# A change to a kernel

A Trainium2 kernel in raw Bass. Each change is traced through the code before it is run; then its result is given, and at the end why.

## The inputs

From the reference program:

~~~python
kernel_name = 'mk_macaron_d1_jaxref_r4_499d14'
~~~

The reference program's inputs, by name, type and shape:

~~~text
L0_attn_x: float32 [16, 512, 256]
L0_attn_norm_w: float32 [256]
L0_attn_norm_b: float32 [256]
L0_attn_Win: float32 [256, 1024]
L0_attn_conv_w: float32 [512, 1, 4]
L0_attn_conv_b: float32 [512]
L0_attn_dt_w: float32 [512, 512]
L0_attn_dt_b: float32 [512]
L0_attn_A_log: float32 [512, 64]
L0_attn_D: float32 [512]
L0_attn_Bp: float32 [512, 64]
L0_attn_Cp: float32 [512, 64]
L0_attn_Wout: float32 [512, 256]
L0_ffn_kernel: float32 [256, 256]
L0_ffn_bias: float32 [256]
L0_ffn_a: float32 [256, 16]
L0_ffn_b: float32 [16, 256]
~~~

## The kernel

This version passes the check below. Parts that the changes do not touch are left out, as marked.

~~~python
from contextlib import ExitStack
import concourse.bass as bass
from concourse import mybir
P = 128
NB, T, DM = 16, 512, 256
DI, DS, DC = 512, 64, 4
RANK = 16
EPS = 1e-5
QMAX = 7.0
# ... lines 10 to 15 stand in the diff
HALF = GN // 2
START = 48
DAR, HR = 2, 4
PAIR = NJ // 2
fp32 = mybir.dt.float32
# ... lines 21 to 27 stand in the diff
        "norm 1": (2, 3, 4, 8), "norm c": (16, 19, 21, 24), "norm 2": (33, 39, 40, 44), "norm 3": (47, 51, 52, 55),
        "turn 1": (18, 21), "x1": (27, 32), "turn c": (35, 37), "out": (42, 46), "turn 3": (58, 60)}
DVES = {"norm 1": (4,), "norm c": (21,), "norm 2": (40,), "norm 3": (52,), "soft": (30, 35, 42, 49)}
POOLS = {"dt": (30, 35, 42, 49), "r": (44,)}
PES = {"xs": (0, 2, 10, 12), "conv": (4, 7, 14, 17), "B": (20,), "C": (23,), "dt": (26, 31, 38, 45), "z": (29, 36, 43, 50),
       "turn u": (34, 41, 48, 53), "y": (6, 11), "turn 1": (16, 19), "ffn 1": (22, 28), "turn c": (33, 35), "ffn c": (37, 42),
       "turn 3": (56, 58)}
PARTS = {"conv": 2, "B": 2, "C": 2, "dt": 2}
LATER = {"y": ((6, 9), (11, 13)), "ffn 1": ((22, 25), (28, 30)), "ffn c": ((37, 40), (42, 44))}
EL = P * T
def at(n):
    return START + n
# ... lines 40 to 45 left out
def tools(nc, ctx, counters=None):
    def sb(name, shape, dt=fp32):
        return ctx.enter_context(nc.sbuf_tensor(name, shape, dt))
    def pb(name, shape, dt=fp32):
        return ctx.enter_context(nc.psum_tensor(name, shape, dt))
    def sem(name):
        s = ctx.enter_context(nc.semaphore(name))
        if counters is not None:
            counters.append(s)
        return s
    return sb, pb, sem
# ... lines 57 to 63 stand in the diff
    k_row, k_col, k_ab, k_one, k_expA, k_d = sem("k_row"), sem("k_col"), sem("k_ab"), sem("k_one"), sem("k_expA"), sem("k_d")
    with nc.Block() as block:
        @block.sync
# ... lines 67 to 75 stand in the diff
            for dst, src in ((c["Win"][:, :, 0:DI], w["Win"][:, 0:DI].rearrange("(k p) m -> p k m", p=P)),
                             (c["dt_w"][:, :, :], w["dt_w"].rearrange("(k p) m -> p k m", p=P)),
# ... lines 78 to 92 stand in the diff
            pool.wait_ge(k_id, 1)
            nc.gpsimd.affine_select(out=c["ident"][:, :], in_=c["ident"][:, :], compare_op=ALU.not_equal, fill=1.0,
# ... lines 95 to 101 stand in the diff
        def _(pe):
            pe.wait_ge(k_id, 2)
            pe.wait_ge(k_chain, 1)
            nc.tensor.matmul(pm[0:1, 0:P], mx[:, :], c["ident"][:, :], start=True, stop=True).then_inc(k_row, 1)
# ... lines 106 to 112 stand in the diff
        @block.vector
        def _(dve):
            n = [0]
            def link(ins):
                n[0] += 1
                ins.then_inc(k_chain, 1)
                dve.wait_ge(k_chain, n[0])
            nc.vector.memset(one[:, :], 1.0).then_inc(k_one, 1)
            dve.wait_ge(k_abs, 1)
            link(nc.vector.reduce_max(mx[:, :], wabs[:, :, :].rearrange("p k f -> p (k f)"), AX.X))
            dve.wait_ge(k_row, 1)
            link(nc.vector.reduce_max(mx1[:, :], pm[0:1, 0:P], AX.X))
            dve.wait_ge(k_col, 1)
            link(nc.vector.tensor_scalar(sc[:, 0:1], pm[:, P:P + 1], 1.0 / QMAX, None, ALU.mult))
            link(nc.vector.reciprocal(sc[:, 1:2], sc[:, 0:1]))
            link(nc.vector.tensor_scalar(sc[:, 2:3], sc[:, 0:1], 0.5, None, ALU.mult))
            link(nc.vector.tensor_scalar(wq[:, :, :], wk[:, :, :], sc[:, 1:2], ROUND, ALU.mult, ALU.add))
            link(nc.vector.tensor_scalar(wabs[:, :, :], wq[:, :, :], ROUND, QMAX, ALU.subtract, ALU.min))
            link(nc.vector.tensor_scalar(wq[:, :, :], wabs[:, :, :], -8.0, sc[:, 2:3], ALU.max, ALU.mult))
# ... lines 132 to 138 stand in the diff
            link(nc.vector.tensor_scalar(c["negA"][:, :, :], c["negA"][:, :, :], -1.0, None, ALU.mult))
            dve.wait_ge(k_id, 2)
# ... lines 141 to 146 stand in the diff
    act.wait_ge(root, at(seq))
    for j in range(NJ):
        last = nc.scalar.activation(junk[:, j, :], x[:, j, :], ACT.Copy, scale=-1.0 / DM, accum_out=mean[:, j:j + 1])
    last.then_inc(tag, 1)
def squares_of(nc, act, tag, x, junk, mean, var, seq):
    act.wait_ge(tag, at(2 * seq + 1))
    for j in range(NJ):
        last = nc.scalar.activation(junk[:, j, :], x[:, j, :], ACT.Square, bias=mean[:, j:j + 1], accum_out=var[:, j:j + 1])
    last.then_inc(tag, 1)
def root_of(nc, act, tag, root, var, sd, seq):
    act.wait_ge(tag, at(2 * seq + 2))
    nc.scalar.activation(sd[:, :], var[:, :], ACT.Sqrt, scale=1.0 / DM, bias=EPS).then_inc(root, 1)
def invert(nc, dve, root, flip, sd, rs, seq):
    dve.wait_ge(root, at(seq + 1))
    nc.vector.reciprocal(rs[:, :], sd[:, :]).then_inc(flip, 1)
def shift_of(nc, pool, flip, mean, rs, bias, seq):
    pool.wait_ge(flip, at(2 * seq + 1))
    nc.gpsimd.tensor_tensor(bias[:, :], mean[:, :], rs[:, :], ALU.mult).then_inc(flip, 1)
def normalize(nc, act, flip, x, out, rs, bias, done, seq):
    act.wait_ge(flip, at(2 * seq + 2))
    for j in range(NJ):
        last = nc.scalar.activation(out[:, j, :], x[:, j, :], ACT.Identity, scale=rs[:, j:j + 1], bias=bias[:, j:j + 1])
    last.then_inc(done, 1)
def layers(nc, sb, pb, sem, counters, c, dram):
    X, X1, XA = sb("X", [P, NJ, DM]), sb("X1", [P, NJ, DM]), sb("XA", [P, NJ, DM])
    X2 = sb("X2", [P, NJ, DM])
    XN, XNT = sb("XN", [P, NJ, DM]), sb("XNT", [P, KM, T])
    junk = sb("junk", [P, NJ, DM], mybir.dt.bfloat16)
    norms = sb("norms", [P, 4, 5, NJ])
    norm1, norm2, norm3, normc = ([norms[:, i, what, :] for what in range(5)] for i in range(4))
    hT, U = sb("hT", [P, KM, T]), sb("U", [P, KI, T])
    xs = sb("xs", [P, 2, DC - 1 + T])
# ... lines 179 to 187 stand in the diff
    Y = [pb(f"Y{k}", [P, T]) for k in range(2)]
    pUB = pb("pUB", [P, 2, 2 * T])
    pP = pb("pP", [P, T])
    pA = pb("pA", [P, 2, DM])
    x_in, x1_done, r_done, r_st, h_out = sem("x_in"), sem("x1_done"), sem("r_done"), sem("r_st"), sem("h_out")
    (ln1, root1, flip1, n1), (ln2, root2, flip2, n2), (ln3, root3, flip3, n3), (lnc, rootc, flipc, nc_done) = (
        [sem(f"{what}{i}") for what in ("ln", "root", "flip", "n")] for i in ("1", "2", "3", "c"))
    t1, t1_out, ffn1, t2 = sem("t1"), sem("t1_out"), sem("ffn1"), sem("t2")
# ... lines 196 to 198 left out
    xs_out, conv, u_done, z_done, b_out, c_out, ut_out = (sem(n) for n in ("xs_out", "conv", "u_done", "z_done", "b_out", "c_out", "ut_out"))
    abs_done, relu_done, exp_done, ln_done, one_done = sem("abs_done"), sem("relu_done"), sem("exp_done"), sem("ln_done"), sem("one_done")
    soft1, soft2, dt_done, du_done = sem("soft1"), sem("soft2"), sem("dt_done"), sem("du_done")
    z_st, c_st, dt_st, ut_st = [sem(f"z_st{i}") for i in range(2)], sem("c_st"), sem("dt_st"), sem("ut_st")
    z_in, du_in = [sem(f"z_in{i}") for i in range(2)], [sem(f"du_in{k}") for k in range(KI)]
    d_in, c_in = [sem(f"d_in{i}") for i in range(2)], [sem(f"c_in{i}") for i in range(2)]
    u_kept, pe_go, d_blank, d_st = sem("u_kept"), sem("pe_go"), sem("d_blank"), sem("d_st")
    decay, forced, state_done, times_c, summed, skip, gated = (sem(n) for n in ("decay", "forced", "state_done", "times_c", "summed", "skip", "gated"))
    def tile_of(d, b, k):
        return dram[d][bass.ds(b, 1), k * P + 1:(k + 1) * P + 1, :].rearrange("o p t -> p (o t)")
    def tokens_of(d, b):
        return dram[d][bass.ds(b, 1)].rearrange("o (j p) d -> p (o j) d", p=P)
    def ffns(b):
        return min(b + 2, NB) if isinstance(b, int) else b + 2
    def steps(engine, step):
# ... lines 214 to 216 left out
        with engine.Fori(1, NB - 2) as b:
            step(b, True, True, True, True)
        step(NB - 2, True, True, True, False)
        step(NB - 1, True, True, False, False)
        step(NB, False, True, False, False)
    begin(nc, counters)
    with nc.Block() as block:
        @block.sync
        def _(sp):
# ... lines 226 to 253 stand in the diff
                sp.wait_ge(z_done, at(KI * q + m + 1))
# ... lines 255 to 261 stand in the diff
            def step(b, scan, close, proj, ffn):
                c_, q, a = b - 1, b + 1, b + 2
                when = SPS
                for n in range(GN):
                    seq = n // 2
                    if close and n == 0:
                        sp.wait_ge(o_st, at(16 * c_))
                    if proj and n == 0:
                        sp.wait_ge(d_blank, at(16 * (DS // 2) * (q + 1)))
                    if ffn and n in when["load x"]:
                        sp.wait_ge(x1_done, at(2 * a))
                        sp.dma_start(X[:, :, :], tokens_of("x", a)).then_inc(x_in, 16)
                    if scan and n % 2 == 0 and seq < 2 * NBLK - 1:
                        load_block(b, seq + 1, GN * b + n)
                    if scan and n in (4, 5):
                        load_du(b, n - 2)
                    if close and n in when["load r"]:
                        sp.wait_ge(r_st, at(16 * c_ + 16))
                        sp.dma_start(X2[:, :, :], tokens_of("r", c_)).then_inc(r_in, 16)
                    if ffn and n % 2 == 0:
                        sp.dma_start(dram["diag"][bass.ds(a, 1), (seq + 1) * EL:(seq + 2) * EL].rearrange("o (p f) -> p (o f)", p=P),
                                     blank[:, :]).then_inc(d_blank, 16)
                    if proj and n in when["store z"]:
                        store_z(q, when["store z"].index(n))
                    if scan and n in when["load z"]:
                        load_z(b, when["load z"].index(n))
                    if close and n in when["store out"]:
# ... lines 289 to 298 stand in the diff
                        store_u(q, when["store u"].index(n))
                    if ffn and n in when["store r"]:
                        sp.wait_ge(r_done, at(a + 1))
                        sp.dma_start(tokens_of("r", a), X1[:, :, :]).then_inc(r_st, 16)
                    if proj and n in (GN - 4, GN - 3):
# ... lines 304 to 310 stand in the diff
            sp.wait_ge(o_st, at(16 * NB))
        @block.scalar
        def _(act):
            def take_xs(q, m):
                act.wait_ge(mm_x, at(KI * q + m + 1))
                act.wait_ge(conv, at(KI * q + m - 1))
                nc.scalar.activation(xs[:, m % 2, DC - 1:], pP[:, :], ACT.Copy).then_inc(xs_out, 1)
            def silu_u(q, m):
# ... lines 319 to 321 left out
                act.wait_ge(skip, at(KI * q - 2))
                act.wait_ge(u_kept, at(2 * q))
                nc.scalar.activation(U[:, m, :], pP[:, :], ACT.Silu, bias=c["conv_b"][:, m:m + 1]).then_inc(u_done, 1)
# ... lines 325 to 328 left out
            def softplus(q, m):
# ... lines 330 to 334 left out
                nc.scalar.activation(absv[:, :], v, ACT.Abs, bias=c["dt_b"][:, m:m + 1]).then_inc(abs_done, 1)
                nc.scalar.activation(relu[:, :], v, ACT.Relu, bias=c["dt_b"][:, m:m + 1]).then_inc(relu_done, 1)
            def logarithm(q, m):
                n = KI * q + m
                act.wait_ge(abs_done, at(n + 1))
                nc.scalar.activation(absv[:, :], absv[:, :], ACT.Exp, scale=-1.0).then_inc(exp_done, 1)
                act.wait_ge(exp_done, at(n + 1))
                nc.scalar.activation(lnv[:, :], absv[:, :], ACT.Ln, bias=1.0).then_inc(ln_done, 1)
                nc.scalar.activation(ev1[:, :], absv[:, :], ACT.Copy, bias=1.0).then_inc(one_done, 1)
# ... lines 344 to 346 left out
                nc.scalar.activation(uto[:, :], pP[:, :], ACT.Copy).then_inc(ut_out, 1)
            def step(b, scan, close, proj, ffn):
                c_, q, a = b - 1, b + 1, b + 2
                when = ACTS
                for n in range(GN):
                    blk, k = n % HALF // 2, 2 * (n // HALF) + n % 2
                    if scan:
                        if blk == 0:
# ... lines 355 to 362 stand in the diff
                        act.wait_ge(u_done, at(KI * q + m + 1))
                        act.wait_ge(skip, at(KI * q))
                        nc.scalar.activation(U2[:, m % 2, :], U[:, m, :], ACT.Copy).then_inc(u_kept, 1)
                    if proj and n in when["xs"]:
                        take_xs(q, when["xs"].index(n))
                    if proj and n in when["u"]:
                        silu_u(q, when["u"].index(n))
                    if close and n in when["x2"]:
# ... lines 371 to 373 left out
                    if close and n == when["norm c"][0]:
# ... lines 375 to 377 left out
                    if close and n == when["norm c"][1]:
                        squares_of(nc, act, lnc, X2, junk, normc[0], normc[1], c_)
                    if close and n == when["norm c"][2]:
                        root_of(nc, act, lnc, rootc, normc[1], normc[2], c_)
                    if close and n == when["norm c"][3]:
# ... lines 383 to 385 left out
                    if close and n in when["turn c"]:
# ... lines 387 to 389 left out
                    if proj and n in when["z"]:
                        silu_z(q, when["z"].index(n))
                    if close and n in when["out"]:
# ... lines 393 to 395 left out
                    if ffn and n == when["norm 1"][0]:
# ... lines 397 to 399 left out
                    if ffn and n == when["norm 1"][1]:
                        squares_of(nc, act, ln1, X, junk, norm1[0], norm1[1], a)
                    if ffn and n == when["norm 1"][2]:
                        root_of(nc, act, ln1, root1, norm1[1], norm1[2], a)
                    if ffn and n == when["norm 1"][3]:
                        act.wait_ge(t2, at(2 * a))
                        normalize(nc, act, flip1, X, XN, norm1[3], norm1[4], n1, a)
                    if proj and n in when["B"]:
                        act.wait_ge(mm_b, at(q + 1))
                        act.wait_ge(d_st, at(16 * 2 * NJ * q))
# ... lines 410 to 416 stand in the diff
                    if proj and n in when["log"]:
                        logarithm(q, when["log"].index(n))
                    if proj and n in when["turn u"]:
                        turned(q, when["turn u"].index(n))
                    if ffn and n in when["turn 1"]:
                        i = when["turn 1"].index(n)
                        act.wait_ge(t1, at(2 * a + i + 1))
                        nc.scalar.activation(XNT[:, :, i * PAIR * P:(i + 1) * PAIR * P], pA[:, :, :], ACT.Copy).then_inc(t1_out, 1)
                    if ffn and n in when["x1"]:
# ... lines 426 to 429 left out
                    if ffn and n == when["norm 2"][0]:
# ... lines 431 to 433 left out
                    if ffn and n == when["norm 2"][1]:
                        squares_of(nc, act, ln2, X1, junk, norm2[0], norm2[1], a)
                    if ffn and n == when["norm 2"][2]:
                        root_of(nc, act, ln2, root2, norm2[1], norm2[2], a)
                    if ffn and n == when["norm 2"][3]:
                        act.wait_ge(r_done, at(a))
                        normalize(nc, act, flip2, X1, XA, norm2[3], norm2[4], n2, a)
                    if ffn and n == when["norm 3"][0]:
# ... lines 442 to 444 left out
                    if ffn and n == when["norm 3"][1]:
                        squares_of(nc, act, ln3, XA, junk, norm3[0], norm3[1], a)
                    if ffn and n == when["norm 3"][2]:
                        root_of(nc, act, ln3, root3, norm3[1], norm3[2], a)
                    if ffn and n == when["norm 3"][3]:
# ... lines 450 to 452 left out
                    if ffn and n in when["turn 3"]:
                        i = when["turn 3"].index(n)
                        act.wait_ge(t2, at(2 * a + i + 1))
                        for k_ in range(KM):
                            last = nc.scalar.activation(hT[:, k_, i * PAIR * P:(i + 1) * PAIR * P], pA[:, k_, :], ACT.Identity,
                                                        scale=c["norm_w"][:, k_:k_ + 1], bias=c["norm_b"][:, k_:k_ + 1])
                        last.then_inc(h_out, 1)
# ... lines 460 to 462 left out
        def _(dve):
            def gate(b, k):
                dve.wait_ge(summed, at(GN * b + HALF * (k // 2) + HALF))
                dve.wait_ge(z_in[k % 2], at(16 * (2 * b + k // 2 + 1)))
                dve.wait_ge(y_mm, at(2 * b))
                nc.vector.tensor_tensor(YG[:, k, :], Y[k % 2][:, :], ZL[:, k % 2, :], ALU.mult).then_inc(gated, 1)
            def step(b, scan, close, proj, ffn):
                c_, q, a = b - 1, b + 1, b + 2
                when = DVES
                for n in range(GN):
                    if close and n == 2:
                        gate(c_, 2)
                        gate(c_, 3)
                    if scan and n == HALF + 2:
                        gate(b, 0)
                        gate(b, 1)
                    if scan:
                        u = GN * b + n
                        for i in range(2):
                            if i == 0:
                                dve.wait_ge(decay, at(u + 1))
                                dve.wait_ge(summed, at(u + 1 - HR))
                            dve.wait_ge(forced, at(2 * u + i + 1))
                            for j in range(2):
                                last = nc.vector.tensor_tensor_scan(H[:, n % HR, 2 * i + j, :], dA[:, n % DAR, 2 * i + j, :],
                                                                    pUB[:, i, :].rearrange("p (t s) -> p s t", s=2)[:, j, :], 0.0,
                                                                    ALU.mult, ALU.add)
                            last.then_inc(state_done, 1)
                    if close and n in when["norm c"]:
                        invert(nc, dve, rootc, flipc, normc[2], normc[3], c_)
                    if proj and n in when["soft"]:
                        m = KI * q + when["soft"].index(n)
                        dve.wait_ge(one_done, at(m + 1))
                        nc.vector.scalar_tensor_tensor(out=ev1[:, :], in0=ev1[:, :], scalar=-1.0, in1=absv[:, :],
                                                       op0=ALU.add, op1=ALU.subtract).then_inc(soft1, 1)
                    if ffn and n in when["norm 1"]:
                        invert(nc, dve, root1, flip1, norm1[2], norm1[3], a)
                    if ffn and n in when["norm 2"]:
                        invert(nc, dve, root2, flip2, norm2[2], norm2[3], a)
                    if ffn and n in when["norm 3"]:
                        invert(nc, dve, root3, flip3, norm3[2], norm3[3], a)
            nc.vector.memset(xs[:, :, 0:DC - 1], 0.0).then_inc(zero, 1)
# ... lines 505 to 507 left out
        @block.gpsimd
        def _(pool):
            def step(b, scan, close, proj, ffn):
                c_, q, a = b - 1, b + 1, b + 2
                when, turns = POOLS, DVES
                for n in range(GN):
                    blk, h = n % HALF // 2, H[:, n % HR]
                    if scan:
                        if n % 2 == 0:
# ... lines 517 to 523 stand in the diff
                        shift_of(nc, pool, flip1, norm1[0], norm1[3], norm1[4], a)
                    if ffn and n in turns["norm 2"]:
                        shift_of(nc, pool, flip2, norm2[0], norm2[3], norm2[4], a)
                    if ffn and n in turns["norm 3"]:
                        shift_of(nc, pool, flip3, norm3[0], norm3[3], norm3[4], a)
                    if proj and n in when["dt"]:
                        m = when["dt"].index(n)
                        s = KI * q + m
                        pool.wait_ge(soft1, at(s + 1))
                        pool.wait_ge(ln_done, at(s + 1))
# ... lines 534 to 540 stand in the diff
                        nc.gpsimd.tensor_tensor(duo[:, :], dto[:, :], U[:, m, :], ALU.mult).then_inc(du_done, 1)
                    if ffn and n in when["r"]:
                        pool.wait_ge(n2, at(a + 1))
                        nc.gpsimd.tensor_tensor(X1[:, :, :], X1[:, :, :], XA[:, :, :], ALU.add).then_inc(r_done, 1)
            steps(pool, step)
        @block.tensor
        def _(pe):
            def project(q, m, col, done):
                for k in range(KM):
                    last = nc.tensor.matmul(pP[:, :], c["Win"][:, k, col + m * P:col + (m + 1) * P], hT[:, k, :],
                                            start=(k == 0), stop=(k == KM - 1))
                last.then_inc(done, 1)
            def convolve(q, m, part):
                for j in (2 * part, 2 * part + 1):
                    last = nc.tensor.matmul(pP[:, :], c["taps"][:, m, j, :], xs[:, m % 2, j:j + T], start=(j == 0), stop=(j == DC - 1))
                if part:
                    last.then_inc(conv, 1)
            def project_u(out, weight, lo, width, part, done):
                for k in (2 * part, 2 * part + 1):
                    last = nc.tensor.matmul(out, weight[:, k, lo:lo + width], U[:, k, :], start=(k == 0), stop=(k == KI - 1))
                if part:
                    last.then_inc(done, 1)
            def columns(x, j):
                return x.rearrange("p (t j) -> p j t", j=NJ)[:, j]
            def turn_b(part):
                for j in (2 * part, 2 * part + 1):
                    for k in range(KI):
                        last = nc.tensor.matmul(pP[:, j * DS:(j + 1) * DS], columns(U[:, k, :], j), c["bc_w"][:, k, 0:DS],
                                                start=(k == 0), stop=(k == KI - 1))
                if part:
                    last.then_inc(mm_b, 1)
            def turn_u():
                for j in range(NJ):
                    last = nc.tensor.matmul(pP[:, j * P:(j + 1) * P], columns(duo[:, :], j), c["ident"][:, :], is_transpose=True,
                                            start=True, stop=True)
                last.then_inc(mm_ut, 1)
            def force(b, n, i):
                blk, k, u = n % HALF // 2, 2 * (n // HALF) + n % 2, GN * b + n
                if i == 0 and blk == 0:
                    pe.wait_ge(du_in[k], at(32 * b + 32))
                if i == 0 and n % 2 == 0:
                    pe.wait_ge(d_in[blk % 2], at(16 * (b * NBLK + n // 4 + 1)))
# ... lines 583 to 595 stand in the diff
                k = 2 * (n // HALF) + n % 2
                pe.wait_ge(u_done, at(KI * b + k + 1))
# ... lines 598 to 619 stand in the diff
                        last = nc.tensor.transpose(pA[:, k, j * P:(j + 1) * P], XN[:, i * PAIR + j, k * P:(k + 1) * P], c["ident"][:, :])
                last.then_inc(done, 1)
            def keep(j, x, i):
                return nc.tensor.matmul(pA[:, j, :], c["ident"][:, :], x[:, i * PAIR + j, :], start=False, stop=True)
            def feed_forward(i, x, j, done):
                lo = (i * PAIR + j) * P
                nc.tensor.matmul(pA[:, j, :], c["ones"][:, :], c["bias"][:, :], start=True, stop=False)
                for k in range(KM):
                    nc.tensor.matmul(pA[:, j, :], XNT[:, k, lo:lo + P], c["Wf"][:, k, :], start=False, stop=False)
                last = keep(j, x, i)
                if j:
                    last.then_inc(done, 1)
            def give_back(i, j):
                for k in range(KI):
                    nc.tensor.matmul(pA[:, j, :], YG[:, k, (i * PAIR + j) * P:(i * PAIR + j + 1) * P], c["Wout"][:, k, :],
                                     start=(k == 0), stop=False)
                last = keep(j, X2, i)
                if j:
                    last.then_inc(y_mm, 1)
            def other(b, n, close, proj, ffn):
                c_, q, a = b - 1, b + 1, b + 2
                for m in range(KI):
                    if proj and n == PES["xs"][m]:
# ... lines 643 to 646 left out
                        pe.wait_ge(u_done, at(KI * q + (2 if m >= 2 else 0)))
                        project(q, m, 0, mm_x)
                    for part in range(2):
                        if proj and n == PES["conv"][m] + part:
                            pe.wait_ge(xs_out, at(KI * q + m // 2 * 2 + 2))
                            pe.wait_ge(u_done, at(KI * q + m))
                            convolve(q, m, part)
                        if proj and n == PES["dt"][m] + part:
                            pe.wait_ge(c_out, at(q + 1))
                            pe.wait_ge(z_done, at(KI * q + m))
                            project_u(pP[:, :], c["dt_w"], m * P, P, part, mm_dt)
                    if proj and n == PES["z"][m]:
                        pe.wait_ge(relu_done, at(KI * q + m + 1))
                        pe.wait_ge(ut_out, at(KI * q + m))
                        project(q, m, DI, mm_z)
                    if proj and n == PES["turn u"][m]:
# ... lines 663 to 666 left out
                for part in range(2):
                    if proj and n == PES["B"][0] + part:
                        pe.wait_ge(u_done, at(KI * q + KI))
                        turn_b(part)
                    if proj and n == PES["C"][0] + part:
                        pe.wait_ge(b_out, at(q + 1))
                        project_u(pP[0:DS, :], c["bc_w"], DS, DS, part, mm_c)
                for i in range(PAIR):
                    for j in range(PAIR):
                        if close and n == LATER["y"][i][j]:
                            pe.wait_ge(gated, at(KI * c_ + KI))
# ... lines 678 to 681 left out
                        if ffn and n == LATER["ffn 1"][i][j]:
# ... lines 683 to 686 left out
                        if close and n == LATER["ffn c"][i][j]:
# ... lines 688 to 691 left out
                    if ffn and n == PES["turn 1"][i]:
# ... lines 693 to 697 left out
                    if close and n == PES["turn c"][i]:
# ... lines 699 to 703 left out
                    if ffn and n == PES["turn 3"][i]:
                        pe.wait_ge(n3, at(a + 1))
                        pe.wait_ge(x1_done, at(2 * a + 2))
                        pe.wait_ge(o_done, at(2 * a - 4))
                        pe.wait_ge(h_out, at(2 * a + i))
                        transpose(i, t2)
            def step(b, scan, close, proj, ffn):
                for n in range(GN):
                    if scan and n + 1 < GN:
# ... lines 713 to 745 stand in the diff
            constants(nc, *tools(nc, own), w, c)
        with ExitStack() as own:
            counters = []
            sb, pb, sem = tools(nc, own, counters)
            layers(nc, sb, pb, sem, counters, c, dram)
def kernel(**inputs):
    import numpy as np
    import concourse.bacc as bacc
    from concourse.bass_utils import run_bass_kernel_spmd
    given = {n.split("_", 2)[2] if not n.endswith("kernel") else "kernel": np.asarray(a) for n, a in inputs.items()}
    given["aT"] = given.pop("a").T
    nc = bacc.Bacc("TRN2", target_bir_lowering=False, num_devices=1)
    arrays, w = {}, {}
    for n, a in given.items():
        arrays["in_" + n] = np.ascontiguousarray(a)
        w[n] = nc.dram_tensor("in_" + n, a.shape, mybir.dt.from_np(a.dtype), kind="ExternalInput").ap()
    out = nc.dram_tensor("out", (NB, T, DM), fp32, kind="ExternalOutput").ap()
# ... lines 763 to 765 left out
~~~

## The check

Each version is built for the chip and then run in the instruction-level simulator with its race detector on. The run must end, and the outputs must be finite and agree with the reference within bounds. A version can fail by a data race, a semaphore race, a deadlock, NaN or inf, wrong values, a read of memory that it has not written, or a refusal by the build. The simulator fills memory that was never written with NaN and refuses most reads of bytes that still belong to an earlier tile.

## Change 1, to the kernel above

~~~diff
--- before.py
+++ after.py
@@ -10,6 +10,7 @@
 ROUND = 12582912.0
 KM, KI, NJ = DM // P, DI // P, T // P
 HP = P // 2
+QP = P // 4
 GS = 4
 NBLK = DS // GS
 GN = NBLK * KI
@@ -21,7 +22,7 @@
 ALU = mybir.AluOpType
 ACT = mybir.ActivationFunctionType
 AX = mybir.AxisListType
-SPS = {"load x": (0,), "load r": (2,), "store B": (25,), "store C": (28,), "store dt": (33, 38, 45, 52), "store z": (33, 40, 47, 54),
+SPS = {"load x": (0,), "load r": (2,), "store B": (25, 25, 25, 25, 25, 25, 25, 25), "store C": (28,), "store dt": (33, 38, 45, 52), "store z": (33, 40, 47, 54),
        "store u": (37, 44, 51, 57), "load z": (28, 29, 36, 37), "store out": (49,), "store r": (50,)}
 ACTS = {"xs": (2, 4, 12, 14), "u": (7, 10, 17, 20), "B": (23,), "C": (26,), "dt": (29, 34, 41, 48), "log": (30, 35, 42, 49),
         "z": (31, 38, 45, 52), "turn u": (36, 43, 50, 56), "keep u": (57, 59), "x2": (11, 15),
@@ -57,7 +58,7 @@
 def constants(nc, sb, pb, sem, w, c):
     wk, aT, lb = sb("wk", [P, KM, DM]), sb("aT", [RANK, DM]), sb("lb", [RANK, DM])
     wabs, wq = sb("wabs", [P, KM, DM]), sb("wq", [P, KM, DM])
-    mx, mx1, one, sc, alog = sb("mx", [P, 1]), sb("mx1", [1, 1]), sb("one", [1, P]), sb("sc", [P, 4]), sb("alog", [P, KI, DS])
+    mx, mx1, one, sc, alog = sb("mx", [P, 1]), sb("mx1", [1, 1]), sb("one", [1, P]), sb("sc", [P, 4]), sb("alog", [P, 2 * KI, DS // 2])
     biasr = sb("biasr", [1, DM])
     pm, pab = pb("pm", [P, 512]), pb("pab", [P, KM, DM])
     k_small, k_big, k_id, k_abs, k_chain = sem("k_small"), sem("k_big"), sem("k_id"), sem("k_abs"), sem("k_chain")
@@ -67,9 +68,11 @@
         def _(sp):
             small = [(wk[:, :, :], w["kernel"].rearrange("(k p) f -> p k f", p=P)), (aT[:, :], w["aT"]), (lb[:, :], w["b"]),
                      (biasr[:, :], w["bias"].rearrange("(o f) -> o f", o=1)),
-                     (alog[:, :, :], w["A_log"].rearrange("(k p) s -> p k s", p=P)),
                      (c["conv_w"][:, :, :], w["conv_w"].rearrange("(k p) o j -> p k (o j)", p=P))]
             small += [(c[n][:, :], w[n].rearrange("(k p) -> p k", p=P)) for n in ("conv_b", "dt_b", "D", "norm_w", "norm_b")]
+            rates = w["A_log"].rearrange("(q r i) (b p t) -> r p q i b t", q=2 * KI, r=2, b=NBLK, p=2)
+            small += [(alog[(2 * r + par) * QP:(2 * r + par + 1) * QP, q, :].rearrange("p (b t) -> p b t", t=2), rates[r, par, q])
+                      for r in range(2) for par in range(2) for q in range(2 * KI)]
             with nc.allow_non_contiguous_dma(reason="a few KiB, once"):
                 for dst, src in small:
                     sp.dma_start(dst, src).then_inc(k_small, 16)
@@ -78,15 +81,14 @@
                              (c["bc_w"][:, :, 0:DS], w["Bp"].rearrange("(k p) m -> p k m", p=P)),
                              (c["bc_w"][:, :, DS:2 * DS], w["Cp"].rearrange("(k p) m -> p k m", p=P))):
                 sp.dma_start(dst, src).then_inc(k_big, 16)
-            for k in range(KI):
-                for r in range(2):
-                    tile, side = k // 2 * 2 + r, k % 2 * HP
-                    ch = k * P + r * HP
-                    sp.dma_start(c["Win"][:, :, DI + tile * P + side:DI + tile * P + side + HP],
-                                 w["Win"][:, DI + ch:DI + ch + HP].rearrange("(k p) m -> p k m", p=P)).then_inc(k_big, 16)
-                    sp.dma_start(c["Wout"][side:side + HP, tile, :], w["Wout"][ch:ch + HP, :]).then_inc(k_big, 16)
-            sp.wait_ge(k_big, (4 + 4 * KI) * 16)
-            sp.wait_ge(k_small, 11 * 16)
+            for tile in range(KI):
+                for q in range(4):
+                    side, ch = q * QP, tile // 2 * 2 * P + q * HP + tile % 2 * QP
+                    sp.dma_start(c["Win"][:, :, DI + tile * P + side:DI + tile * P + side + QP],
+                                 w["Win"][:, DI + ch:DI + ch + QP].rearrange("(k p) m -> p k m", p=P)).then_inc(k_big, 16)
+                    sp.dma_start(c["Wout"][side:side + QP, tile, :], w["Wout"][ch:ch + QP, :]).then_inc(k_big, 16)
+            sp.wait_ge(k_big, (4 + 8 * KI) * 16)
+            sp.wait_ge(k_small, (10 + 8 * KI) * 16)
         @block.gpsimd
         def _(pool):
             nc.gpsimd.memset(c["ident"][:, :], 0.0).then_inc(k_id, 1)
@@ -95,7 +97,7 @@
                                     base=0, pattern=[[-1, P]], channel_multiplier=1).then_inc(k_id, 1)
         @block.scalar
         def _(act):
-            act.wait_ge(k_small, 11 * 16)
+            act.wait_ge(k_small, (10 + 8 * KI) * 16)
             nc.scalar.activation(wabs[:, :, :], wk[:, :, :], ACT.Abs).then_inc(k_abs, 1)
             nc.scalar.activation(c["negA"][:, :, :], alog[:, :, :], ACT.Exp).then_inc(k_expA, 1)
         @block.tensor
@@ -106,7 +108,7 @@
             pe.wait_ge(k_one, 1)
             pe.wait_ge(k_chain, 2)
             nc.tensor.matmul(pm[:, P:P + 1], one[:, :], mx1[:, :], start=True, stop=True).then_inc(k_col, 1)
-            pe.wait_ge(k_small, 11 * 16)
+            pe.wait_ge(k_small, (10 + 8 * KI) * 16)
             for k in range(KM):
                 nc.tensor.matmul(pab[:, k, :], aT[:, k * P:(k + 1) * P], lb[:, :], start=(k == 0), stop=(k == KM - 1),
                                  skip_group_check=True).then_inc(k_ab, 1)
@@ -132,7 +134,7 @@
             dve.wait_ge(k_ab, KM)
             link(nc.vector.scalar_tensor_tensor(out=c["Wf"][:, :, :], in0=pab[:, :, :], scalar=0.5, in1=wq[:, :, :],
                                                 op0=ALU.mult, op1=ALU.add))
-            dve.wait_ge(k_small, 11 * 16)
+            dve.wait_ge(k_small, (10 + 8 * KI) * 16)
             link(nc.vector.tensor_scalar(c["bias"][:, :], biasr[:, :], 0.5, None, ALU.mult))
             link(nc.vector.tensor_copy(c["ones"][:, :], one[:, :]))
             dve.wait_ge(k_expA, 1)
@@ -141,6 +143,9 @@
             for k in range(KI):
                 for j in range(DC):
                     nc.vector.tensor_scalar(c["taps"][:, k, j, :], c["ident"][:, :], c["conv_w"][:, k, j:j + 1], None, ALU.mult).then_inc(k_d, 1)
+            link(nc.vector.tensor_tensor(c["sel"][:, :], c["ident"][:, 0:QP], c["ident"][:, QP:2 * QP], ALU.add))
+            for part in (2, 3):
+                link(nc.vector.tensor_tensor(c["sel"][:, :], c["sel"][:, :], c["ident"][:, part * QP:(part + 1) * QP], ALU.add))
             for k in range(KI):
                 nc.vector.tensor_scalar(c["diagD"][:, k, :], c["ident"][:, :], c["D"][:, k:k + 1], None, ALU.mult).then_inc(k_d, 1)
 def mean_of(nc, act, tag, root, x, junk, mean, seq):
@@ -179,9 +184,9 @@
     zo, Co = sb("zo", [P, 2, T]), sb("Co", [DS, T])
     absv, lnv, ev1, relu = (sb(n, [P, T]) for n in ("absv", "lnv", "ev1", "relu"))
     dto, duo, uto = sb("dto", [P, T]), sb("duo", [P, T]), sb("uto", [P, T])
-    DT, UT, ZL = sb("DT", [P, KI, T]), sb("UT", [P, KI, T]), sb("ZL", [P, 2, T])
+    DT, UT, ZL = sb("DT", [P, KI, 2, T]), sb("UT", [P, KI, T]), sb("ZL", [P, 2, T])
     U2 = sb("U2", [P, 2, T])
-    Bd, Cb = sb("Bd", [P, 2, 2, T]), sb("Cb", [P, 2, GS, T])
+    Bd, Cb = sb("Bd", [P, 2, NJ, HP, GS]), sb("Cb", [P, 2, 2, T])
     BT, blank = sb("BT", [P, NJ, DS]), sb("blank", [P, T])
     dA, H = sb("dA", [P, DAR, GS, T]), sb("H", [P, HR, GS, T])
     YG = sb("YG", [P, KI, T])
@@ -226,28 +231,29 @@
             def load_block(b, seq, units):
                 blk = seq % NBLK
                 sp.wait_ge(forced, at(2 * units))
-                diag = dram["diag"][bass.ds(b, 1), (2 * blk + 1) * EL:(2 * blk + 3) * EL].rearrange("o (i p f) -> p (o i) f", p=P, f=T)
-                sp.dma_start(Bd[:, seq % 2], diag).then_inc(d_in[seq % 2], 16)
+                diag = dram["diag"][bass.ds(b, 1), (2 * blk + 1) * EL:(2 * blk + 3) * EL].rearrange("o (p f) -> p (o f)", p=P)
+                sp.dma_start(Bd[:, seq % 2].rearrange("p j t s -> p (j t s)"), diag).then_inc(d_in[seq % 2], 16)
                 sp.wait_ge(times_c, at(2 * units))
-                rows = dram["c"][bass.ds(b, 1), GS * blk + 1:GS * (blk + 1) + 1, :].rearrange("o s t -> o (s t)")
-                sp.dma_start(Cb[:, seq % 2].rearrange("p s t -> p (s t)"), rows.to_broadcast([P, GS * T])).then_inc(c_in[seq % 2], 16)
-            def store_diagonals(q):
+                rows = dram["c"][bass.ds(b, 1), 2 * GS * blk + 1:2 * GS * (blk + 1) + 1, :].rearrange("o (p s) t -> p (o s t)", p=4)
+                rows = rows.unsqueeze(1).to_broadcast([4, QP, 2 * T])
+                sp.dma_start(Cb[:, seq % 2].rearrange("p s t -> p (s t)"), rows).then_inc(c_in[seq % 2], 16)
+            def store_diagonals(q, part):
                 sp.wait_ge(b_out, at(q + 1))
-                with nc.allow_non_contiguous_dma(reason="pairs of numbers on diagonals"):
-                    for j in range(NJ):
-                        for r in range(2):
-                            lo = EL + r * HP * T + j * P
-                            spot = dram["diag"][bass.ds(q, 1), lo:lo + DS // 2 * EL].rearrange("o (i x) -> (o i) x", x=EL)
-                            spot = spot[:, 0:HP * (T + 2)].rearrange("i (p x) -> p i x", x=T + 2)[:, :, 0:2]
-                            sp.dma_start(spot, BT[r * HP:r * HP + HP, j, :].rearrange("p (i s) -> p i s", s=2)).then_inc(d_st, 16)
+                j, r = part // 2, part % 2
+                with nc.allow_non_contiguous_dma(reason="four numbers each on diagonals"):
+                    lo = EL + r * HP * 2 * T + j * HP * GS
+                    spot = dram["diag"][bass.ds(q, 1), lo:lo + NBLK * 2 * EL].rearrange("o (i x) -> (o i) x", x=2 * EL)
+                    spot = spot[:, 0:HP * (2 * T + GS)].rearrange("i (p x) -> p i x", x=2 * T + GS)[:, :, 0:GS]
+                    sp.dma_start(spot, BT[r * HP:r * HP + HP, j, :].rearrange("p (i s) -> p i s", s=GS)).then_inc(d_st, 16)
             def load_z(b, k):
                 sp.wait_ge(gated, at(KI * b + k - 1))
                 sp.wait_ge(z_st[k % 2], at(16 * (2 * b + k // 2 + 1)))
                 sp.dma_start(ZL[:, k % 2, :], tile_of("z", b, k)).then_inc(z_in[k % 2], 16)
             def load_du(b, k):
                 sp.wait_ge(decay, at(GN * (b - 1) + HALF * (k // 2) + HALF - 1 + k % 2))
-                sp.wait_ge(dt_st, at(16 * (KI * b + k + 1)))
-                sp.dma_start(DT[:, k, :], tile_of("dt", b, k)).then_inc(du_in[k], 16)
+                sp.wait_ge(dt_st, at(32 * (KI * b + k + 1)))
+                rows = dram["dt"][bass.ds(b, 1), 2 * k * P + 1:2 * (k + 1) * P + 1, :].rearrange("o (h p) t -> p (o h) t", p=P)
+                sp.dma_start(DT[:, k], rows).then_inc(du_in[k], 16)
                 sp.wait_ge(ut_st, at(16 * (KI * b + k + 1)))
                 sp.dma_start(UT[:, k, :], tile_of("ut", b, k)).then_inc(du_in[k], 16)
             def store_z(q, m):
@@ -255,7 +261,9 @@
                 sp.dma_start(tile_of("z", q, m), zo[:, m % 2, :]).then_inc(z_st[m % 2], 16)
             def store_dt(q, m):
                 sp.wait_ge(dt_done, at(KI * q + m + 1))
-                sp.dma_start(tile_of("dt", q, m), dto[:, :]).then_inc(dt_st, 16)
+                rows = dram["dt"][bass.ds(q, 1), 2 * m * P + 1:2 * (m + 1) * P + 1, :].rearrange("o (x p i) t -> p (o x) i t", p=2, i=QP)
+                for par in range(2):
+                    sp.dma_start(rows[par], dto[:, :]).then_inc(dt_st, 16)
             def store_u(q, m):
                 sp.wait_ge(ut_out, at(KI * q + m + 1))
                 sp.dma_start(tile_of("ut", q, m), uto[:, :]).then_inc(ut_st, 16)
@@ -289,10 +297,12 @@
                         sp.wait_ge(o_done, at(2 * c_ + 2))
                         sp.dma_start(tokens_of("out", c_), X2[:, :, :]).then_inc(o_st, 16)
                     if proj and n in when["store B"]:
-                        store_diagonals(q)
+                        [store_diagonals(q, x) for x in range(8)]
                     if proj and n in when["store C"]:
                         sp.wait_ge(c_out, at(q + 1))
-                        sp.dma_start(dram["c"][bass.ds(q, 1), 1:DS + 1, :].rearrange("o p t -> p (o t)"), Co[:, :]).then_inc(c_st, 16)
+                        rows = dram["c"][bass.ds(q, 1), 1:2 * DS + 1, :].rearrange("o (g r s) t -> r (o g) s t", r=2, s=GS)
+                        for r in range(2):
+                            sp.dma_start(rows[r], Co[:, :]).then_inc(c_st, 16)
                     if proj and n in when["store dt"]:
                         store_dt(q, when["store dt"].index(n))
                     if proj and n in when["store u"]:
@@ -304,7 +314,7 @@
                         load_du(q, n - GN + 4)
                     if proj and n == GN - 2:
                         sp.wait_ge(d_st, at(16 * 2 * NJ * (q + 1)))
-                        sp.wait_ge(c_st, at(16 * q + 16))
+                        sp.wait_ge(c_st, at(32 * q + 32))
                         load_block(q, 0, GN * q - 2)
             sp.wait_ge(zero, at(2))
             steps(sp, step)
@@ -355,8 +365,8 @@
                             act.wait_ge(du_in[k], at(32 * b + 32))
                         act.wait_ge(state_done, at(2 * (GN * b + n + 1 - DAR)))
                         for j in range(GS):
-                            last = nc.scalar.activation(dA[:, n % DAR, j, :], DT[:, k, :], ACT.Exp,
-                                                        scale=c["negA"][:, k, GS * blk + j:GS * blk + j + 1])
+                            last = nc.scalar.activation(dA[:, n % DAR, j, :], DT[:, k, j // 2, :], ACT.Exp,
+                                                        scale=c["negA"][:, 2 * k + j // 2, 2 * blk + j % 2:2 * blk + j % 2 + 1])
                         last.then_inc(decay, 1)
                     if proj and n in when["keep u"]:
                         m = 2 + when["keep u"].index(n)
@@ -410,7 +420,7 @@
                         nc.scalar.activation(BT[:, :, :].rearrange("p j s -> p (j s)"), pP[:, 0:NJ * DS], ACT.Copy).then_inc(b_out, 1)
                     if proj and n in when["C"]:
                         act.wait_ge(mm_c, at(q + 1))
-                        act.wait_ge(c_st, at(16 * q))
+                        act.wait_ge(c_st, at(32 * q))
                         nc.scalar.activation(Co[:, :], pP[0:DS, :], ACT.Copy).then_inc(c_out, 1)
                     if proj and n in when["dt"]:
                         softplus(q, when["dt"].index(n))
@@ -517,7 +527,7 @@
                             pool.wait_ge(c_in[blk % 2], at(16 * (b * NBLK + n // 4 + 1)))
                         for j in range(0, GS, 2):
                             pool.wait_ge(state_done, at(2 * (GN * b + n) + j // 2 + 1))
-                            nc.gpsimd.tensor_tensor(h[:, j:j + 2, :], h[:, j:j + 2, :], Cb[:, blk % 2, j:j + 2, :], ALU.mult).then_inc(times_c, 1)
+                            nc.gpsimd.tensor_tensor(h[:, j:j + 2, :], h[:, j:j + 2, :], Cb[:, blk % 2], ALU.mult).then_inc(times_c, 1)
                     if close and n in turns["norm c"]:
                         shift_of(nc, pool, flipc, normc[0], normc[3], normc[4], c_)
                     if ffn and n in turns["norm 1"]:
@@ -534,7 +544,7 @@
                         nc.gpsimd.tensor_tensor(lnv[:, :], lnv[:, :], ev1[:, :], ALU.subtract).then_inc(soft2, 1)
                         pool.wait_ge(soft2, at(s + 1))
                         pool.wait_ge(relu_done, at(s + 1))
-                        pool.wait_ge(dt_st, at(16 * s))
+                        pool.wait_ge(dt_st, at(32 * s))
                         nc.gpsimd.tensor_tensor(dto[:, :], lnv[:, :], relu[:, :], ALU.add).then_inc(dt_done, 1)
                         pool.wait_ge(dt_done, at(s + 1))
                         pool.wait_ge(mm_ut, at(s))
@@ -583,13 +593,13 @@
                 pe.wait_ge(state_done, at(2 * u + i - 1))
                 pe.sem_inc(pe_go, 1)
                 for j in range(NJ):
-                    for r in range(2):
-                        rows = slice(r * HP, r * HP + HP)
-                        for h in range(2):
-                            side = slice(h * HP, h * HP + HP)
-                            out = pUB[side, i, r * T:(r + 1) * T].rearrange("p (t j s) -> p j t s", j=NJ, s=2)[:, j]
-                            last = nc.tensor.matmul(out, UT[rows, k, j * P + h * HP:j * P + h * HP + HP],
-                                                    Bd[rows, blk % 2, i, j * P:(j + 1) * P].rearrange("p (t s) -> p t s", s=2),
+                    for quarter in range(4):
+                        ch = j * P + i * HP + quarter // 2 * QP
+                        for r in range(2):
+                            rows = slice(r * HP, r * HP + HP)
+                            out = pUB[quarter * QP:(quarter + 1) * QP, i, r * T:(r + 1) * T].rearrange("p (t j s) -> p j t s", j=NJ, s=2)[:, j]
+                            last = nc.tensor.matmul(out, UT[rows, k, ch:ch + QP],
+                                                    Bd[rows, blk % 2, j, :, quarter % 2 * 2:quarter % 2 * 2 + 2],
                                                     start=True, stop=True)
                 last.then_inc(forced, 1)
             def skip_over(b, n):
@@ -598,22 +608,21 @@
                 pe.wait_ge(u_kept, at(2 * b + max(k - 1, 0)))
                 pe.wait_ge(gated, at(KI * b + k // 2 * 2))
                 pe.sem_inc(pe_go, 1)
-                for r in range(2):
-                    rows, side = slice(r * HP, r * HP + HP), slice(k % 2 * HP, k % 2 * HP + HP)
-                    last = nc.tensor.matmul(Y[r][side, :], c["diagD"][rows, k, rows], U[rows, k, :] if k < 2 else U2[rows, k - 2, :],
-                                            start=True, stop=False)
+                for h, r in ((0, 0), (1, 1), (0, 1), (1, 0)):
+                    rows, lo, q = slice(h * HP, h * HP + HP), h * HP + r * QP, 2 * (k % 2) + h
+                    last = nc.tensor.matmul(Y[r][q * QP:(q + 1) * QP, :], c["diagD"][rows, k, lo:lo + QP],
+                                            U[rows, k, :] if k < 2 else U2[rows, k - 2, :], start=True, stop=False)
                 last.then_inc(skip, 1)
-            def add_states(b, n, half):
-                pe.wait_ge(times_c, at(2 * (GN * b + n + 1) + half + 1))
+            def add_states(b, n):
+                pe.wait_ge(times_c, at(2 * (GN * b + n + 2)))
                 pe.sem_inc(pe_go, 1)
-                for j in (2 * half, 2 * half + 1):
-                    for r in range(2):
-                        rows = slice(r * HP, r * HP + HP)
-                        for i in range(2):
-                            last = nc.tensor.matmul(Y[r][i * HP:i * HP + HP, :], c["ident"][rows, rows], H[rows, (n + i) % HR, j, :],
-                                                    start=False, stop=(n % HALF == HALF - 2 and j == GS - 1))
-                if half:
-                    last.then_inc(summed, 2)
+                for j in range(2):
+                    for q in range(4):
+                        for r in range(2):
+                            rows = slice(r * HP, r * HP + HP)
+                            last = nc.tensor.matmul(Y[r][q * QP:(q + 1) * QP, :], c["sel"][rows, :], H[rows, (n + q // 2) % HR, q % 2 * 2 + j, :],
+                                                    start=False, stop=(n % HALF == HALF - 2 and j == 1))
+                last.then_inc(summed, 2)
             def transpose(i, done):
                 for j in range(PAIR):
                     for k in range(KM):
@@ -713,33 +722,28 @@
                         force(b, n + 1, 0)
                     if proj and n + 1 == GN:
                         force(b + 1, 0, 0)
-                    if n % 2:
-                        other(b, n, close, proj, ffn)
-                    if scan and n % 2 == 0 and n:
-                        add_states(b, n - 2, 1)
-                    if close and n == 0:
-                        add_states(b - 1, GN - 2, 1)
+                    other(b, n, close, proj, ffn)
+                    if scan and n % HALF == 2:
+                        skip_over(b, n - 2)
+                        skip_over(b, n - 1)
                     if scan and n + 1 < GN:
                         force(b, n + 1, 1)
                     if proj and n + 1 == GN:
                         force(b + 1, 0, 1)
-                    if n % 2 == 0:
-                        other(b, n, close, proj, ffn)
-                    if scan and n % HALF == 1:
-                        skip_over(b, n - 1)
-                        skip_over(b, n)
-                    if scan and n % 2:
-                        add_states(b, n - 1, 0)
+                    if scan and n % 2 == 0 and n:
+                        add_states(b, n - 2)
+                    if close and n == 0:
+                        add_states(b - 1, GN - 2)
             steps(pe, step)
 def macaron(nc, w, out):
     dram = {"x": w["x"], "out": out}
-    for name, shape in (("r", [NB, T, DM]), ("z", [NB, DI + 1, T]), ("dt", [NB, DI + 1, T]), ("ut", [NB, DI + 1, T]),
-                        ("c", [NB, DS + 1, T]), ("diag", [NB, (DS // 2 + 2) * EL])):
+    for name, shape in (("r", [NB, T, DM]), ("z", [NB, 2 * DI + 1, T]), ("dt", [NB, 2 * DI + 1, T]), ("ut", [NB, 2 * DI + 1, T]),
+                        ("c", [NB, 2 * DS + 1, T]), ("diag", [NB, (DS // 2 + 3) * EL])):
         dram[name] = nc.dram_tensor("scratch_" + name, shape, fp32).ap()
     with ExitStack() as ctx:
         sb, _, _ = tools(nc, ctx)
         c = {n: sb("w_" + n, s) for n, s in (
-            ("ident", [P, P]), ("taps", [P, KI, DC, P]), ("diagD", [P, KI, P]), ("negA", [P, KI, DS]), ("Wf", [P, KM, DM]), ("bias", [1, DM]), ("ones", [1, P]),
+            ("ident", [P, P]), ("sel", [P, QP]), ("taps", [P, KI, DC, P]), ("diagD", [P, KI, P]), ("negA", [P, 2 * KI, DS // 2]), ("Wf", [P, KM, DM]), ("bias", [1, DM]), ("ones", [1, P]),
             ("conv_w", [P, KI, DC]), ("conv_b", [P, KI]), ("dt_b", [P, KI]), ("D", [P, KI]), ("norm_w", [P, KM]), ("norm_b", [P, KM]),
             ("Wout", [P, KI, DM]), ("Win", [P, KM, 2 * DI]), ("dt_w", [P, KI, DI]), ("bc_w", [P, KI, 2 * DS]))}
         with ExitStack() as own:
~~~

### Trace

1. The hunks in order.
   - Adds QP = 32. "store B" becomes eight 25s.
   - `constants`: `alog` [P, 8, 32]; A_log in 32 DMAs on `k_small`; Win/Wout in quarters on `k_big`; new `sel` built on VectorE.
   - Tiles: DT [P,4,2,T], Bd [P,2,4,64,4], Cb [P,2,2,T].
   - SP: `diag`, `c` and `dt` get new layouts; `c_st` and `dt_st` count 32 per store.
   - ScalarE: `dA` indices. GpSimd: the Cb operand.
   - PE: `force`, `skip_over` and `add_states` work on 32-partition outputs, in a new order per step.
   - Scratch shapes grow, and `w_sel` is allocated.

2. Setup counts. `small` loses alog (11 - 1 = 10) and gains r×par×q = 2·2·8 = 32, so (10 + 8·KI)·16 = 672 matches. `k_big` has 4 loads plus 4·4·2 = 32, which is 4 + 8·KI. All four `k_small` waits printed in the diff move to the new figure. Closed.

3. Is `sel` written before it is read? `dve.wait_ge(k_id, 2)` precedes it, and each add goes through `link`, which waits on `k_chain`. That matters because the Trainium skill's Vector page warns that a read after a write on the same engine is not safe by order alone. PE waits on `k_chain` only at 1 and 2, reached earlier. The result is sel[p, c] = 1 where p % 32 = c. Its reader sits in the later block, after the last `link` has waited. Closed.

4. Channel and state map. `force` with i, quarter uses channel i·64 + (quarter//2)·32 + c and states (quarter%2)·2 + s. `store_dt` puts channel x·32+i at row x·64 + par·32 + i; the load gives DT[p, k, h], so h=0, quarter 2x+par holds channel x·32+i, and h=1 holds 64 more. alog places q = 2k+h, r, par at quarter 2r+par, with states 4b+2par+t. The activation reads `negA[:, 2*k + j//2, 2*blk + j%2]`. All three agree.

5. Diagonals. In `lo = EL + r*HP*2*T + j*HP*GS`, a row is 1024 numbers and each step is 1028, so partition r·64+p gets columns j·256 + 4p + s. Bd as (j t s) is 4·64·4 = 1024, giving entry [j, t=p, s]. Last write for i=15, r=1, j=3: 32·EL + 768 + 63·1028 + 4 = 33·EL exactly. The blanks cover EL to 33·EL (32 DMAs), so no unwritten byte is loaded. The slice end, 34·EL + 768, lies under 35·EL. Eight stores post 128 = 16·2·NJ on `d_st`. Closed.

6. The `c` path. Co state 4g+s goes to rows 8g + 4r + s, with two stores of 16, so 32 per q; the waits say `at(32 * q + 32)` and `at(32 * q)`. A block loads 8 rows as 4 quarters of two rows: states 01, 23, 01, 23, each repeated over 32 partitions. Cb is [P,2,T], equal to `h[:, j:j+2, :]`. The SBUF sides [128,T], [64,T] and [128,1024] are paired with three-dimensional DRAM patterns of the same element count and order; the Trainium skill does not say whether the builder insists on equal shapes.

7. `dt_st`: two stores of 16 per tile. GpSimd waits 32·s before rewriting `dto`, and `load_du` waits 32·(KI·b+k+1). Both full counts are covered.

8. Matmul values. `add_states`: Y[r], quarter q, takes H slot (n + q//2) % 4 and index (q%2)·2 + j, with `sel[rows]` adding the two state quarters. That is channel (q%2)·64 + r·32 + c of tile k with parity q//2. `skip_over` writes q = 2(k%2)+h with lo = h·64 + r·32: the same channel. Win/Wout use tile//2·256 + q·64 + (tile%2)·32, again the same.

9. Can a `start=True` wipe another sum? The zero region is bank × quadrants written; each 32-partition output is one quadrant, and both skips precede that half's first `add_states`. `gated` at KI·b + 0 or + 2 protects Y from the previous gate. `force` outputs: r picks the bank, 64·4·2 = 512 columns, each matmul a group of its own.

10. Do row tiles collide in `skip_over`? The order is (0,0), (1,1), (0,1), (1,0). Matmuls (1,1) from rows 64 and (0,1) from rows 0 both go to Y[1], in quadrants 2(k%2)+1 and 2(k%2). The PSUM page quotes a warning against different row tiles sharing a bank at once; its measured collision for PE writes is one bank × quadrant, and those here are different quadrants. `add_states` later writes a skip's quadrant from the other row tile at times, but 32 `force` matmuls and a `times_c` wait stand between. This remains a risk, not a demonstrated failure.

11. The new PE order. DVE unit n needs `summed` n - 3. While PE stands in `other(b, n)` for even n, `summed` is n - 2, which would let DVE scan through n + 1, and `forced` lets it scan unit n and the first half of n + 1. Checks: z at 36 needs `ut_out` from ACT 36, whose decay waits only for unit 34. dt at 38 needs ACT z at 38, waiting for unit 36. Turn 3 at 56 needs ACT 55, hence unit 53. At n = 34 `skip_over` needs the gates at DVE step 34; they need `summed` 32, posted at PE step 32. At n = 2 the gates of c_ need the sum from PE step 0. The last step, NB, posts `add_states(b - 1, GN - 2)` through `close`. No cycle appears in the printed waits.

12. Reuse. U is rewritten after `skip` KI·q - 2, which the pair at n = 2 reaches. U2 waits for KI·q, reached at n = 34. H slots wait on `summed`, and `add_states` waits for `times_c` of both units. `pUB` half i waits state_done 2u+i-1. Bd and Cb reloads wait `forced` and `times_c` at 2·units, one use earlier. Each is held.

13. Space. DT +8192, Cb -8192, Bd 0, sel +128. Layers sum to 173400 bytes and constants to 38144, total 211544; of the 224 KiB about 208 KiB is usable. The previous total, 211416, is also below that and passes; about 1,200 bytes remain, barring tiles in left-out lines. New starting partitions are 0, 32, 64 and 96, as the PE page asks.

14. Weighing: indices, counts and order all close. The riskiest new access is (0,1) after (1,1) on Y[1] in `skip_over`; the quarter slice `q * QP:(q + 1) * QP` puts them in separate quadrants. Shape strictness of the regrouped DMAs is the other doubt. The forecast is that the version passes.

Verdict before the run: it passes the check (chance of passing: 71 in 100).

### Result

The version failed with a data race.

~~~text
PsumBankConflict: PSUM bank conflict (core 0): PE WRITE(Y1) and the earlier PE WRITE(Y1) both use PSUM bank 1, partitions 0-31, and nothing orders them: the earlier instruction is PE instruction #383 and engine PE is only synchronized with PE instructions through #346. PSUM collision: two Tensor Engine matmuls from different row tiles (stationary operands at SBUF partitions 0 and 64, tiling mode 64x32) write the same PSUM bank quadrant (partitions 0-31 and 0-31) without ordering. The PE array runs different row tiles of one tiling mode concurrently; on trn2 this is NRT error 1004 (PSUM_COLLISION) at 4 or more fp32 columns per matmul and silently wrong sums at 1-2 columns.
Prior Instruction I-10113 :  PE Matmult out=[dt.float32@Y1_set:[[512, 32], [1, 512]]] in=[dt.float32@U_set:[[2048, 64], [1, 512]], dt.float32@w_diagD_set+32:[[512, 64], [1, 32]]] start_tensor_calc=True stop_tensor_calc=False tile_size=(64, 32) tile_position=(0, 0) 
Current Instruction I-10160 :  PE Matmult out=[dt.float32@Y1_set:[[512, 32], [1, 512]]] in=[dt.float32@H_set+524288:[[8192, 64], [1, 512]], dt.float32@w_sel_set+2048:[[32, 64], [1, 32]]] start_tensor_calc=False stop_tensor_calc=False tile_size=(64, 32) tile_position=(64, 0) 
~~~

## Trying a fix

Step 10 named this pair: `skip_over` (0,1) writes Y1, partitions 0-31, from row 0 (#383); `add_states` does so from row 64. Its `times_c` wait reaches only earlier `force` matmuls, hence "through #346". The half's first `add_states` must wait for both skips to complete, through `skip`.

~~~diff
--- before.py
+++ after.py
@@ -615,4 +615,6 @@
                 last.then_inc(skip, 1)
             def add_states(b, n):
+                if n % HALF == 0:
+                    pe.wait_ge(skip, at(KI * b + 2 * (n // HALF) + 2))
                 pe.wait_ge(times_c, at(2 * (GN * b + n + 2)))
                 pe.sem_inc(pe_go, 1)
~~~

For n = 0 and 32 the wait asks KI·b + 2 and KI·b + 4, exactly what the two skips issued earlier in that PE step post, so it cannot deadlock. Later sums keep one row tile per bank, and the next skips are ordered behind them by `gated`. No tile grows. The remaining risk is a fault in the new layouts or the new PE order that the early stop hid; the recounts found none. Chance of passing: 85 in 100.

The patched version passed the check.

The run confirms that the two writes of Y1 are ordered in the simulator; the patched version was not run on a chip. The patch cures the fault: the sum waits for the skips themselves. The note before that run explains "through #346" wrongly. For n = 0 the `times_c` wait covers units 0 and 1 only. The 37 matmuls after #346, up to #383, are 32 of `force(b, 3, 0)`, 2 of `project` and 3 of `skip_over`, so #346 is the last matmul of `force(b, 2, 1)`; PE knows it done from the `state_done` wait in `force(b, 3, 1)`. Neither wait reaches the skip. The patch gives up any overlap of the skips with that half's first sums, including those in the same row tile, which needed no wait. The wait could also stand in `step`, right after the two `skip_over` calls, but would then hold `force` too.

## Why change 1 failed

The deciding rule comes from the message and the PSUM page: writes from different row tiles of one tiling mode into one bank quadrant may run at the same time, and collide, unless software orders them. Before the change, `skip_over` and `add_states` both took `rows` from r for `Y[r]`, so each bank had one row tile.

On a chip: the pages confirm the hazard, but with 32 force matmuls issued between, whether this pair overlaps is unclear (not run).

The trace in hindsight. Step 10 raised the right hazard, left it as a risk and played it down on a wrong ground: "32 `force` matmuls and a `times_c` wait stand between". Neither was traced back to the skip. The wait `at(2 * (GN * b + n + 2))` with n = 0 concerns units whose forces precede the skip, and intervening matmuls were taken for ordering without a rule. The "at times" of that step covers every skip with h different from r, on Y0 as on Y1.

In `skip_over` the old `rows` for `Y[r]` is `slice(r * HP, r * HP + HP)` and the new one is `slice(h * HP, h * HP + HP)`, while `add_states` keeps r: this shows the break by reading alone.

Step 14's claim that order closes was therefore false. It then named (0, 1) after (1, 1) as the riskiest pair; those touch different quadrants and were not reported. Steps 8 and 9 hold on the channels and the zero regions, but neither asks whether an earlier write has finished.

To carry over. When a change regroups matmuls into row tiles, list for each PSUM bank quadrant the row tile and tiling mode of every writer, and accept a change of row tile within one tiling mode only behind an explicit drain, or where a wait is shown to depend on the earlier write itself, or on a matmul issued after it, since matmuls complete in program order; a wait that depends only on work issued before that write does not order it.
